# Rebalancing the weight-magnitude sums between ScalarE and VectorE, and rescheduling VectorE's quantisation, scale and second-chunk work in the start-up phase

A Trainium2 kernel in raw Bass, reviewed for correctness before it was run.

## The reference

~~~python
import numpy as np
import jax
import jax.numpy as jnp
def _softmax(x, axis=-1):
    return jax.nn.softmax(x, axis=axis)
def _gelu(x):
    return jax.nn.gelu(x, approximate=True)
def _silu(x):
    return jax.nn.silu(x)
def _sigmoid(x):
    return jax.nn.sigmoid(x)
def _layernorm(x, axis=-1, eps=1e-05):
    m = jnp.mean(x, axis=axis, keepdims=True)
    v = jnp.var(x, axis=axis, keepdims=True)
    return (x - m) / jnp.sqrt(v + eps)
def _scatter_add(tgt, idx, src, axis=0):
    return tgt.at[idx].add(src)
def _segment_sum(src, seg, n):
    return jax.ops.segment_sum(src, seg, n)
kernel_name = 'mk_adaln_ffn_d1_seqx_r4_18b7fc'
def setup_inputs(seed: int=0):
    np.random.seed(seed)
    _w = jnp.asarray
    def _rec_inputs():
        import jax
        import jax.numpy as jnp
        _rk = jax.random.key(seed)
        x = -0.000125 + 0.9999 * jax.random.normal(jax.random.fold_in(_rk, 1), (64, 64, 1024), jnp.float32)
        _lenS = 64 - jax.random.randint(jax.random.fold_in(_rk, 7), (64,), 0, max(1, 64 // 4) + 1, jnp.int32)
        _lenS2 = 64 - jax.random.randint(jax.random.fold_in(_rk, 8), (64,), 0, max(1, 64 // 4) + 1, jnp.int32)
        cond_128 = 0.0061147 + 1.02565 * jax.random.normal(jax.random.fold_in(_rk, 11), (64, 128), jnp.float32)
        return (x, cond_128)
    x, cond_128 = _rec_inputs()
    def _L0_cond_setup():
        import jax, jax.numpy as jnp
        import numpy as np
        K = 8
        T = 1.0
        D_EMBD = 128
        IN_C = 64
        OUT_C = 64
        BS = 32
        H = 1024
        HID = 128
        key = jax.random.key(seed)
        ks = jax.random.split(key, 10)
        s = lambda fan_in: 1.0 / np.sqrt(fan_in)
        return {'x': jax.random.normal(ks[0], (BS, IN_C, H), dtype=jnp.float32), 'embedding': jax.random.normal(ks[1], (BS, D_EMBD), dtype=jnp.float32), 'W0': jax.random.normal(ks[2], (D_EMBD, HID), dtype=jnp.float32) * s(D_EMBD), 'b0': jnp.zeros((HID,), dtype=jnp.float32), 'W1': jax.random.normal(ks[3], (HID, HID), dtype=jnp.float32) * s(HID), 'b1': jnp.zeros((HID,), dtype=jnp.float32), 'W2': jax.random.normal(ks[4], (HID, K), dtype=jnp.float32) * s(HID), 'b2': jnp.zeros((K,), dtype=jnp.float32), 'weight': jax.random.normal(ks[5], (K, OUT_C, IN_C, 1), dtype=jnp.float32) * s(IN_C), 'bias_k': jax.random.normal(ks[6], (K, OUT_C), dtype=jnp.float32) * 0.1}
    _L0_cond_all = _L0_cond_setup()
    _L0_cond_in = {k: v for k, v in _L0_cond_all.items() if k in ('W0', 'b0', 'W1', 'b1', 'W2', 'b2', 'weight', 'bias_k')}
    del _L0_cond_all
    def _L0_ffn_setup():
        import jax, jax.numpy as jnp
        import numpy as np
        EPS = 1e-05
        def _bitlinear(x, w):
            scale = jnp.mean(jnp.abs(w))
            q = jnp.round(jnp.clip(w / (scale + EPS), -1.0, 1.0))
            deq = q * scale
            return x @ deq.T
        key = jax.random.key(seed)
        k1, k2, k3, k4 = jax.random.split(key, 4)
        B, S, H, I = (4, 512, 1024, 2752)
        return {'hidden_states': jax.random.normal(k1, (B, S, H), dtype=jnp.float32), 'w_gate': jax.random.normal(k2, (I, H), dtype=jnp.float32) * 0.02, 'w_up': jax.random.normal(k3, (I, H), dtype=jnp.float32) * 0.02, 'w_down': jax.random.normal(k4, (H, I), dtype=jnp.float32) * 0.02}
    _L0_ffn_all = _L0_ffn_setup()
    _L0_ffn_in = {k: v for k, v in _L0_ffn_all.items() if k in ('w_gate', 'w_up', 'w_down')}
    del _L0_ffn_all
    return {'x': x, 'cond_128': cond_128, 'L0_cond_W0': _L0_cond_in['W0'], 'L0_cond_b0': _L0_cond_in['b0'], 'L0_cond_W1': _L0_cond_in['W1'], 'L0_cond_b1': _L0_cond_in['b1'], 'L0_cond_W2': _L0_cond_in['W2'], 'L0_cond_b2': _L0_cond_in['b2'], 'L0_cond_weight': _L0_cond_in['weight'], 'L0_cond_bias_k': _L0_cond_in['bias_k'], 'L0_ffn_w_gate': _L0_ffn_in['w_gate'], 'L0_ffn_w_up': _L0_ffn_in['w_up'], 'L0_ffn_w_down': _L0_ffn_in['w_down']}
def reference(x, cond_128, L0_cond_W0, L0_cond_b0, L0_cond_W1, L0_cond_b1, L0_cond_W2, L0_cond_b2, L0_cond_weight, L0_cond_bias_k, L0_ffn_w_gate, L0_ffn_w_up, L0_ffn_w_down):
    import jax
    import jax.numpy as jnp
    def _L0_cond_ref(x, embedding, W0, b0, W1, b1, W2, b2, weight, bias_k):
        import jax, jax.numpy as jnp
        import numpy as np
        K = 8
        T = 1.0
        D_EMBD = 128
        IN_C = 64
        OUT_C = 64
        BS = 32
        H = 1024
        HID = 128
        h = jax.nn.gelu(embedding @ W0 + b0, approximate=False)
        h = jax.nn.gelu(h @ W1 + b1, approximate=False)
        att = jax.nn.softmax((h @ W2 + b2) / T, axis=-1)
        agg_w = jnp.einsum('bk,koi->boi', att, weight[..., 0])
        agg_b = att @ bias_k
        out = jnp.einsum('boi,bih->boh', agg_w, x) + agg_b[:, :, None]
        return out
    def _L0_ffn_ref(hidden_states, w_gate, w_up, w_down):
        import jax, jax.numpy as jnp
        import numpy as np
        EPS = 1e-05
        def _bitlinear(x, w):
            scale = jnp.mean(jnp.abs(w))
            q = jnp.round(jnp.clip(w / (scale + EPS), -1.0, 1.0))
            deq = q * scale
            return x @ deq.T
        gate = _bitlinear(hidden_states, w_gate)
        up = _bitlinear(hidden_states, w_up)
        inter = gate * up
        out = _bitlinear(inter, w_down)
        return out
    x = x + _L0_ffn_ref(_L0_cond_ref(x, cond_128, L0_cond_W0, L0_cond_b0, L0_cond_W1, L0_cond_b1, L0_cond_W2, L0_cond_b2, L0_cond_weight, L0_cond_bias_k), L0_ffn_w_gate, L0_ffn_w_up, L0_ffn_w_down)
    return x
_drawn_inputs = setup_inputs
def setup_inputs(seed=0):
    import zlib
    import numpy as np
    out = dict(_drawn_inputs(seed))
    spreads = {'L0_cond_b0': (0.0, 0.8), 'L0_cond_b1': (0.0, 2.0), 'L0_cond_b2': (0.0, 2.0)}
    factors = {'cond_128': 7.162,
     'L0_cond_W0': 6.831,
     'L0_cond_W1': 6.348,
     'L0_cond_W2': 6.016,
     'L0_cond_weight': 2.848,
     'L0_cond_bias_k': 8.0,
     'L0_ffn_w_gate': 2.936,
     'L0_ffn_w_up': 2.809,
     'L0_ffn_w_down': 2.813}
    for name, (base, spread) in spreads.items():
        noise = np.random.default_rng([zlib.crc32(name.encode()), seed]).standard_normal(out[name].shape)
        drawn = base * np.exp(spread * noise) if base else spread * noise
        out[name] = jnp.asarray(drawn.astype(out[name].dtype))
    for name, factor in factors.items():
        out[name] = (out[name] * factor).astype(out[name].dtype)
    return out
~~~

## The kernel before

This version passed the check below.

Parts that the change does not touch are left out, as marked.

~~~python
import concourse.bass as bass
from concourse import mybir
from contextlib import ExitStack
def adaln_ternary_ffn(nc: bass.Bass, x, cond, w0, b0, w1, b1, w2, b2, wk, bias_k, w_gate, w_up, w_down, out):
    f32, bf16, f16, f8, i32 = (mybir.dt.float32, mybir.dt.bfloat16, mybir.dt.float16,
                               mybir.dt.float8e4, mybir.dt.int32)
    ALU, ACT, AX = mybir.AluOpType, mybir.ActivationFunctionType, mybir.AxisListType
    P = 128
    B, C, H = x.shape
    F = w_gate.shape[0]
    NK = wk.shape[0]
    EPS = 1e-5
    TOK = 512
    NT = TOK // P
    NC = B * C // TOK
    BC = TOK // C
    KH = H // P
    FT = F // P
    FR = F - FT * P
    assert FR == 64 and C == 64
    GU = 2 * FT + 1
    UP = FT + 1
    HB = H // TOK
    DN = NT * HB
    OO = P // NK
    OG = C // OO
    CT = 1024
    DP = -(-F // CT)
    L1_LOG = 14
    PROD = 2.0 ** -15
    EXPONENT = 0x7F800000
    NG, ND = FT + 1, KH * DP
    NQ = 2 * NG + ND
    tiles = []
    for w, order in ((w_gate, range(NG)), (w_up, [FT, *range(FT)])):
        for f in order:
            rows = min(P, F - f * P)
            tiles.append((w[f * P:f * P + rows, :], rows, H))
    for r in range(KH):
        for m in range(DP):
            cols = min(CT, F - m * CT)
            tiles.append((w_down[r * P:(r + 1) * P, m * CT:m * CT + cols], P, cols))
    SLOTS = ([("xr", t) for t in range(4)] + [("raw", 0)], [("wd", i) for i in range(5)],
             [("wu", i) for i in range(5)], [("inter", i) for i in range(3, 10)], [("ys", i) for i in range(4)])
    base, wd, wu, it, yy = SLOTS
    loads = []
    loads += [(n, True, True, s) for n, s in enumerate(wd + base + it + wu)]
    loads += [(NG + m, True, False, s) for m, s in zip((19, 20, 21), wd)]
    held = wd[3:] + base + wd[:3] + yy + [("prod", 0)] + it[3:]
    loads += [(NG + m, True, True, s) for m, s in zip([*range(4, 19), *range(4)], held)]
    loads += [(NG + m, False, True, s) for m, s in zip((19, 20, 21), held)]
    HOLD = 9
    loads += [(2 * NG + n, True, False, (base[1:] + wd[:3])[i % 7]) for i, n in enumerate(range(HOLD, ND))]
    last = yy + [base[4], base[3], base[1], base[2], base[0]]
    loads += [(2 * NG + n, True, True, s) for n, s in enumerate(last)]
    loads += [(2 * NG + n, False, True, last[(n - HOLD) % HOLD]) for n in range(HOLD, ND)]
    def hidden(n):
        return n if n < NG else (n - 1) % NG
    summed = [e for e, (n, s, _, _) in enumerate(loads) if s]
    q_load = {n: e for e, (n, _, q, _) in enumerate(loads) if q}
    assert len(summed) == NQ and sorted(q_load) == list(range(NQ))
    SCD = 3
    SUM_DVE = (0, 1, 7, 10, 17, 19, 21)
    on_act = [i not in SUM_DVE if i < NG else i % 4 != 1 if i < 2 * NG else
              i % 3 != 1 if i < 2 * NG + 12 else i % 3 == 1 for i in range(NQ)]
    def sum_count(i):
        return on_act[i], sum(on_act[k] == on_act[i] for k in range(i + 1))
    order0 = [("T", 0)]
    nt, ns = 1, NG
    def extend(what, first, count):
        order0.extend((what, first + i) for i in range(count))
        return first + count
    for f in range(FT):
        order0.append(("G", f))
        if f < 11:
            ns = extend("S", ns, 1 if f == 0 else 3 if f == 9 else 2)
        if f == 10:
            order0.append(("M", 1))
        elif f == 11:
            order0.append(("W", 1))
        nt = extend("T", nt, 1 if f == 10 else 0 if f == 11 else 2)
        if f >= 15:
            ns = extend("S", ns, 2)
    for u in range(UP):
        order0.append(("U", u))
        ns = extend("S", ns, min(4, NQ - ns))
        if u == 2:
            order0.append(("M", 2))
        if u == 3:
            order0.append(("W", 2))
        nt = extend("T", nt, min(1 if u < 4 else 1 + u % 2, (2 * NG if u < 4 else NQ) - nt))
    assert nt == NQ and ns == NQ
    ctx = ExitStack()
    with ctx:
        def sb(name, shape, dt):
            return ctx.enter_context(nc.sbuf_tensor(name, shape, dt))
        def sem(name):
            return ctx.enter_context(nc.semaphore(name))
        wgT = sb("wgT", [P, KH, FT * P], f8)
        wuT = sb("wuT", [P, KH, FT * P], f8)
        wrT = sb("wrT", [P, KH, 2 * FR], f8)
        wdT = sb("wdT", [P, FT + 1, H], f8)
        inter = sb("inter", [P, FT, TOK], f32)
        inter_r = sb("inter_r", [P, TOK], f16)
        yp = sb("yp", [P, KH, 2, TOK], f16)
        ys = sb("ys", [P, KH, TOK], f32)
        xa = sb("xa", [P, NT, H], f32)
        xr = sb("xr", [P, NT, H], f32)
        aT = sb("aT", [P, B // 2, C], f32)
        ablk = sb("ablk", [P, NT, P], f32)
        bprod = sb("bprod", [NK, TOK], f32)
        bbc = sb("bbc", [P, TOK], f32)
        prod = sb("prod", [P, 2, TOK], f32)
        g_r = sb("g_r", [P, TOK], f32)
        hi_r = sb("hi_r", [P, TOK], f16)
        ab = sb("ab", [P, 2, TOK], bf16)
        l1 = sb("l1", [P, TOK], bf16)
        p2 = sb("p2", [P, TOK], f32)
        p2b = l1[0:1, :]
        scl = bbc
        raw5 = sb("raw5", [P, CT], f32)
        NM = 4
        msk = sb("msk", [P, NM, CT], f8)
        gts = [ab[:, :, :].rearrange("p a n -> p (a n)"), bbc[:, :].bitcast(bf16)]
        junk = msk[:, :, :].rearrange("p m n -> p (m n)").bitcast(bf16)
        identb = sb("identb", [P, P], bf16)
        onesb = sb("onesb", [P, P], bf16)
        ones = sb("ones", [P, P], f32)
        attT = sb("attT", [NK, B], f32)
        biask = sb("biask", [NK, C], f32)
        wsum = sb("wsum", [P, ND], f32)
        tot = sb("tot", [P, 3], f32)
        mean = sb("mean", [P, 3], f32)
        thr = sb("thr", [P, 3], f32)
        nthr = sb("nthr", [P, 3], f32)
        kk = sb("kk", [P, 3], f32)
        p2t = sb("p2t", [P, NT], f32)
        osc = sb("osc", [P, NT], f32)
        def slot(which, i):
            if which == "xr":
                return xr[:, i, :]
            if which == "raw":
                return raw5[:, :]
            if which == "prod":
                return prod[:, :, :].rearrange("p a n -> p (a n)")
            if which == "inter":
                return inter[:, 2 * i:2 * i + 2, :].rearrange("p a n -> p (a n)")
            if which == "ys":
                return ys[:, 2 * i:2 * i + 2, :].rearrange("p a n -> p (a n)")
            w = {"wu": wuT, "wd": wdT}[which][:, :, :].rearrange("p a n -> p (a n)")
            return w[:, i * 4 * CT:(i + 1) * 4 * CT].bitcast(f32)
        def raw(e):
            n, _, _, s = loads[e]
            return slot(*s)[0:tiles[n][1], 0:tiles[n][2]]
        def part(f, i):
            return inter[:, f, :].bitcast(f16)[:, i * TOK:(i + 1) * TOK]
        def early(n):
            return inter[:, n, :]
        w0_sb, w1_sb = early(0)[:, 0:P], early(0)[:, P:2 * P]
        w2_sb = early(0)[:, 2 * P:2 * P + NK]
        b0_sb, b1_sb = early(0)[:, 272:273], early(0)[:, 273:274]
        b2_sb = early(0)[0:B, 280:280 + NK]
        lg = early(0)[0:B, 290:290 + NK]
        ex = early(0)[0:B, 300:300 + NK]
# ... lines 165 to 184 left out
        ps = [ctx.enter_context(nc.psum_tensor(f"ps{i}", [P, TOK], f32)) for i in range(8)]
        GUB, DNB, YB = ps[0:4], ps[4:6], ps[6:8]
        psb = [p[:, :].bitcast(bf16) for p in ps]
        ps8 = [p[:, :].bitcast(f8) for p in ps]
        def quantised(n):
            rows, cols = tiles[n][1:]
            src, buf = raw(q_load[n]), msk[0:rows, n % NM, :]
            both = cols // (2 * P) * 2 * P
            parts = [(src[:, 0:both].rearrange("p (i c) -> p i c", i=2),
# ... lines 194 to 253 left out
        s_o = sem("s_o")
        s_kk = sem("s_kk")
        s_turn_pe, s_turn_pool = sem("s_turn_pe"), sem("s_turn_pool")
        s_st = [sem(f"s_st{t}") for t in range(NT)]
# ... lines 258 to 261 left out
        def _(sp):
            small = {
                1: (s_cond, ((cond_sb, cond), (w0_sb, w0), (b0_sb, b0[:, None]))),
                2: (s_cond2, ((w1_sb, w1), (b1_sb, b1[:, None]), (w2_sb, w2),
                              (b2_sb, b2[None, :].broadcast_to([B, NK])))),
                3: (s_cond3, ((biask[:, :], bias_k),
                              (wk_sb[:, :, 0, :], wk.rearrange("k (a g) i z -> (k a) g (i z)", g=OG)),
# ... lines 269 to 278 left out
            for e, (n, _, _, s) in enumerate(loads):
# ... lines 280 to 284 left out
                if s in last_in:
                    n0, _, quant, _ = loads[last_in[s]]
                    if quant:
                        sp.wait_ge(s_q, n0 + 1)
                    else:
                        act, count = sum_count(summed.index(last_in[s]))
                        sp.wait_ge(s_sum_act if act else s_sum_dve, count)
                elif s[0] == "ys":
                    sp.wait_ge(s_yhi, KH)
# ... lines 294 to 312 left out
        def _(pool):
# ... lines 314 to 323 left out
            def next_chunk(c):
                nc.gpsimd.tensor_tensor(
                    bprod[:, :].rearrange("k (b o) -> k b o", o=C),
                    attT[:, bass.ds(c * BC, BC)].unsqueeze(2).broadcast_to([NK, BC, C]),
                    biask[:, :].unsqueeze(1).broadcast_to([NK, BC, C]), ALU.mult).then_inc(s_bprod, 1)
                if isinstance(c, int) and c == 0:
                    return
                for h in range(2):
                    pool.wait_ge(s_bprod if h == 0 else s_ablk, c + 1 if h == 0 else 2 * c + 1)
                    pool.sem_inc(s_turn_pool, 1)
                    block_diagonal(nc.gpsimd, c, h)
# ... lines 335 to 338 left out
            for k in range(SCD, KH):
                nc.gpsimd.tensor_tensor(ys[:, k, :], ys[:, k, :], scl[:, :], ALU.mult).then_inc(s_yscp, 1)
            for n in range(1, NQ, 2):
                m = min(n // NG, 2)
                raw_arrived(pool, q_load[n])
# ... lines 344 to 350 left out
                nc.gpsimd.tensor_scalar(gts[n // 2 % 2][0:rows, 0:cols], raw(q_load[n]),
                                        thr[0:rows, m:m + 1], None, ALU.is_gt).then_inc(s_gt, 1)
            def chunk(c):
                pool.wait_ge(s_y, KH * c + KH)
# ... lines 355 to 361 left out
        def _(pe):
# ... lines 363 to 387 left out
            def agg_b(c):
# ... lines 389 to 391 left out
                mm(YB[1][:, :], ones[0:NK, :], bprod[:, :]).then_inc(s_bb, 1)
            def conv(c, k):
                if k == 0:
                    pe.wait_ge(s_x, 16 * (c + 1))
# ... lines 396 to 411 left out
            def total(m):
                pe.wait_ge(s_tot, m + 1)
                pe.wait_ge(s_sum_act, sum(on_act[:(NG, 2 * NG, NQ)[m]]))
                if m == 0:
                    pe.wait_ge(s_pos, 1)
                else:
                    pe.wait_ge(s_mean, m)
                mm(YB[0][:, 0:1], ones[:, :], tot[:, m:m + 1]).then_inc(s_totm, 1)
            def transpose(n):
# ... lines 421 to 426 left out
                width = both + cols % (2 * P)
                buf = msk[0:rows, n % NM, :].bitcast(bf16)
                for q in range(0, width, P):
                    w = min(P, width - q)
# ... lines 431 to 435 left out
            def group(c, j):
                if j < 4:
                    if isinstance(c, int) and c == 0:
                        pe.wait_ge(s_aggv, 2 * (OG + j + 1))
                    else:
                        pe.wait_ge(s_uv, UP * c)
                elif j - 4 < FT:
                    pe.wait_ge(s_gv, FT * c + j - 3)
                else:
                    pe.wait_ge(s_uv, UP * c + j - 3 - FT)
                waited(c)
                for k in range(KH):
# ... lines 448 to 452 left out
                    elif j == FT:
                        w = wrT[:, k, :]
                    else:
                        w = wuT[:, k, (j - UP) * P:(j - UP + 1) * P]
                    for i in range(2):
                        last = mm(GUB[j % 4][:, :], w, yp[:, k, i, :], start=(k + i == 0), stop=(k == KH - 1 and i == 1))
                last.then_inc(s_gu, 1)
            def down(c, d):
# ... lines 461 to 463 left out
                elif isinstance(c, int) and c == 0:
                    pe.wait_ge(s_te, NQ)
                else:
                    pe.wait_ge(s_o, DN * c)
                cols = slice(n * TOK, (n + 1) * TOK)
                if d == 0:
                    pe.wait_ge(s_ulo, UP * c + 1)
                waited(c)
                mm(DNB[d % 2][:, :], inter_r[:, t * P:(t + 1) * P], wdT[:, FT, cols], start=True, stop=False)
                for f in range(FT):
                    if d == 0:
                        pe.wait_ge(s_ulo, UP * c + f + 2)
                        waited(c)
                    for i in range(2):
# ... lines 478 to 488 left out
            for k in range(KH):
                conv(0, k)
                if k % 2:
                    agg_w(1, k // 2)
            norms(0)
            norms_T(0)
            total(0)
            for what, n in order0:
                if what == "T":
                    transpose(n)
                elif what == "W":
                    total(n)
                elif what == "G":
                    if n == 0:
                        pe.wait_ge(s_te, 1)
                    else:
                        pe.wait_ge(s_te, n + 1)
                    group(0, n)
                elif what == "U":
                    pe.wait_ge(s_te, NG + n + 1)
                    group(0, FT + n)
                    if n == UP - 3:
                        agg_b(1)
            for k in range(KH):
                conv(1, k)
            downs(0, True)
            def chunk(c, more):
                for j in range(GU):
                    group(c, j)
                    if more and j == UP + 9:
                        agg_b(c + 1)
                    if more and j - UP - 11 in range(KH):
                        conv(c + 1, j - UP - 11)
                downs(c, more)
            with pe.Fori(1, NC - 1) as c:
# ... lines 524 to 526 left out
        def _(act):
# ... lines 528 to 534 left out
            def hi_y(c, k):
                if isinstance(c, int) and c == 0 and k >= SCD:
                    act.wait_ge(s_yscp, k - SCD + 1)
                else:
                    act.wait_ge(s_ysc, KH * c + k + 1 - (0 if isinstance(c, int) and c == 0 else KH - SCD))
                nc.scalar.copy(yp[:, k, 0, :], ys[:, k, :]).then_inc(s_yhi, 1)
            def residual(c, t):
                act.wait_ge(s_x, 16 * (c + 1))
                if isinstance(c, int) and c == 0:
                    act.wait_ge(s_q, 1 + max(n for n, e in q_load.items() if loads[e][3] == ("xr", t)))
                else:
                    act.wait_ge(s_st[t], 16 * HB * c)
                nc.scalar.copy(xr[:, t, :], xa[:, t, :]).then_inc(s_xr, 1)
            def raw_sum(i):
                e = summed[i]
                n = loads[e][0]
                rows, col = tiles[n][1], hidden(n) if n < 2 * NG else n - 2 * NG
                if i == NG or i == 2 * NG:
                    act.wait_ge(s_tot, i // NG)
                raw_arrived(act, e)
                a, bufs = sum_count(i)[1], 2 if i < NG else 1
                if a > bufs:
                    act.wait_ge(s_sum_act, a - bufs)
                dst = junk[:, a % 2 * CT:(a % 2 + 1) * CT] if i < NG else g_r[:, :].bitcast(bf16)
                nc.scalar.activation(dst[0:rows, 0:tiles[n][2]], raw(e), ACT.Abs,
                                     accum_out=wsum[0:rows, col:col + 1]).then_inc(s_sum_act, 1)
            act.wait_ge(s_pe, 2)
            nc.scalar.activation(h1, ps[1][:, 0:B], ACT.Gelu, bias=b0_sb).then_inc(s_ca, 1)
            act.wait_ge(s_pe, 3)
            nc.scalar.activation(h2, ps[2][:, 0:B], ACT.Gelu, bias=b1_sb).then_inc(s_ca, 1)
            act.wait_ge(s_cv, 3)
            nc.scalar.activation(ex, lg, ACT.Exp, bias=nmx, accum_out=esum).then_inc(s_ca, 1)
            for n in (2, 3):
                raw_sum(n)
            def copy_T(n):
                act.wait_ge(s_t, n + 1)
                bank = ps8[4 + n % 2]
                pairs = bank[:, 0:KH * P].rearrange("p (q f i) -> p i q f", f=P, i=2)
                def blocks(dst):
                    return dst.rearrange("p (i q) f -> p i q f", i=2)
                if n < 2 * NG:
                    f = hidden(n)
                    if f < FT:
                        dst = (wgT, wuT)[n // NG][:, :, f * P:(f + 1) * P]
                    else:
                        dst = wrT[:, :, (n // NG) * FR:(n // NG + 1) * FR]
                    rows = tiles[n][1]
                    nc.scalar.copy(blocks(dst), pairs[:, :, :, 0:rows], saturate=False).then_inc(s_te, 1)
                    return
                r, m = divmod(n - 2 * NG, DP)
                f0, nf = m * (CT // P), min(CT // P, FT - m * (CT // P))
                last = nc.scalar.copy(blocks(wdT[:, f0:f0 + nf // 2 * 2, r * P:(r + 1) * P]),
                                      pairs[:, :, 0:nf // 2, :], saturate=False)
                if f0 + nf == FT:
                    nc.scalar.copy(wdT[:, FT - 1, r * P:(r + 1) * P], pairs[:, 0, nf // 2, :], saturate=False)
                    for h in range(2):
                        last = nc.scalar.copy(wdT[h * FR:(h + 1) * FR, FT, r * P:(r + 1) * P],
                                              pairs[0:FR, 0, nf // 2 + 1, :], saturate=False)
                last.then_inc(s_te, 1)
            for k, n in enumerate((4, 5, 6, 8, 9, 11, 12, 13)):
                raw_sum(n)
                magnitudes(0, k)
            for n, tiles_y in ((14, ()), (15, ()), (16, (0, 1)), (18, (2, 3, 4)), (20, (5, 6, 7))):
                raw_sum(n)
                for k in tiles_y:
                    hi_y(0, k)
            copy_T(0)
            def gate(c, f):
                act.wait_ge(s_gu, GU * c + f + 1)
                if f == 0 and not (isinstance(c, int) and c == 0):
                    act.wait_ge(s_dn, DN * c)
                if isinstance(c, int) and c == 0:
                    for n, e in q_load.items():
                        if loads[e][3] == ("inter", f // 2):
                            act.wait_ge(s_q, n + 1)
                nc.scalar.copy(inter[:, f, :], GUB[f % 4][:, :]).then_inc(s_gv, 1)
            def up(c, u):
                if u == 0:
                    act.wait_ge(s_gu, GU * c + FT + 1)
                    if isinstance(c, int) and c == 0:
                        before = [n for what, n in order0[:order0.index(("U", 0))] if what == "S"]
                        act.wait_ge(s_sum_act, sum(on_act[:max(before) + 1]))
                    nc.scalar.copy(g_r[C:P, :], GUB[FT % 4][0:C, :]).then_inc(s_gr, 1)
                    act.wait_ge(s_uv, UP * c + 1)
                    nc.scalar.copy(hi_r[C:P, :], prod[C:P, 0, :]).then_inc(s_hir, 1)
                    nc.scalar.copy(inter_r[0:C, :], prod[C:P, 0, :]).then_inc(s_uhi, 1)
                else:
                    act.wait_ge(s_uv, UP * c + u + 1)
                    nc.scalar.copy(part(u - 1, 0), prod[:, u % 2, :]).then_inc(s_uhi, 1)
            for what, n in order0:
                if what == "T" and n:
                    copy_T(n)
                elif what == "G":
                    gate(0, n)
                elif what == "U":
                    up(0, n)
                    if n - 15 in range(NT):
                        residual(0, n - 15)
                elif what == "S" and on_act[n]:
                    raw_sum(n)
            for k in range(KH):
                magnitudes(1, k)
            for k in range(KH):
                hi_y(1, k)
            def chunk(c, more):
                for f in range(FT):
                    gate(c, f)
                    if f - 4 in range(NT):
                        residual(c, f - 4)
                for u in range(UP):
                    up(c, u)
                    if more and u - 12 in range(KH):
# ... lines 647 to 654 left out
        def _(dve):
            V = nc.vector
            def raw_sum(i):
                e = summed[i]
                n = loads[e][0]
                rows, col = tiles[n][1], hidden(n) if n < 2 * NG else n - 2 * NG
                raw_arrived(dve, e)
                V.tensor_reduce(wsum[0:rows, col:col + 1], raw(e), AX.X, ALU.add,
# ... lines 663 to 671 left out
            dve.wait_ge(s_cv, 4)
            V.tensor_scalar(att, ex, rsum, None, ALU.mult).then_inc(s_cv, 1)
            V.tensor_reduce(mask, ident.rearrange("p (k o) -> p o k", o=OO), AX.X, ALU.add).then_inc(s_cv, 1)
            dve.wait_ge(s_cv, 5)
# ... lines 676 to 682 left out
            for h in range(2):
                V.tensor_tensor(attd[:, h, :, :],
                                attrT[:, h * B // 2:(h + 1) * B // 2].unsqueeze(1).broadcast_to([P, OO, B // 2]),
                                mask.unsqueeze(2).broadcast_to([P, OO, B // 2]), ALU.mult).then_inc(s_cv, 1)
            for g in range(OG):
                dve.wait_ge(s_agg, g + 1)
                agg_copy(0, g)
                if g < 2:
                    raw_sum(g)
            dve.wait_ge(s_aggv, 2 * OG)
            for h in range(2):
                block_diagonal(V, 0, h)
            def agg_b(c):
                dve.wait_ge(s_bb, c + 1)
                V.tensor_copy(bbc[:, :], YB[1][:, :]).then_inc(s_bbv, 1)
            def conv(c, k):
                dve.wait_ge(s_y, KH * c + k + 1)
                if k == 0:
# ... lines 701 to 709 left out
            def add_l1(c, k):
                dve.wait_ge(s_abs, KH * c + k + 1)
                if k == 0:
                    if not (isinstance(c, int) and c == 0):
                        dve.wait_ge(s_norm, c)
                    V.tensor_copy(l1[:, :], ab[:, 0, :]).then_inc(s_l1, 1)
                else:
                    dve.wait_ge(s_l1, KH * c + k)
                    V.tensor_tensor(l1[:, :], l1[:, :], ab[:, k % 2, :], ALU.add).then_inc(s_l1, 1)
            def scales(c):
                dve.wait_ge(s_norm, c + 1)
                V.tensor_scalar(p2[:, :], YB[0][:, :], 2.0 ** -60, None, ALU.max).then_inc(s_pos, 1)
                dve.wait_ge(s_pos, c + 1)
                V.tensor_scalar(p2[:, :].bitcast(i32), p2[:, :].bitcast(i32), EXPONENT, None,
                                ALU.bitwise_and).then_inc(s_p2, 1)
                dve.wait_ge(s_p2, c + 1)
                V.tensor_scalar(scl[:, :].bitcast(i32), p2[:, :].bitcast(i32), -1.0,
                                float((2 * 127 + L1_LOG) << 23), ALU.mult, ALU.add).then_inc(s_scl, 1)
                V.tensor_copy(p2b[:, :], p2[0:1, :]).then_inc(s_p2b, 1)
                dve.wait_ge(s_scl, c + 1)
            def scale_y(c, k):
                V.tensor_tensor(ys[:, k, :], ys[:, k, :], scl[:, :], ALU.mult).then_inc(s_ysc, 1)
            def split_y(c, k):
                dve.wait_ge(s_yhi, KH * c + k + 1)
                V.tensor_tensor(yp[:, k, 1, :], ys[:, k, :], yp[:, k, 0, :], ALU.subtract).then_inc(s_ylo, 1)
            def out_scales(c):
                dve.wait_ge(s_p2T, c + 1)
                V.tensor_copy(p2t[:, :], YB[1][:, 0:NT]).then_inc(s_p2v, 1)
            def out_scales2(c):
                dve.wait_ge(s_p2v, c + 1)
                dve.wait_ge(s_kk, 3)
                V.scalar_tensor_tensor(osc[:, :], p2t[:, :], kk[:, 2:3], p2t[:, :],
                                       ALU.mult, ALU.mult).then_inc(s_osc, 1)
            def partition_sums(m, n):
                i = (NG, 2 * NG, NQ)[m]
                dve.wait_ge(s_sum_act, sum(on_act[:i]))
                dve.wait_ge(s_sum_dve, i - sum(on_act[:i]))
                V.tensor_reduce(tot[:, m:m + 1], wsum[:, 0:n], AX.X, ALU.add).then_inc(s_tot, 1)
            def threshold(m):
                dve.wait_ge(s_totm, m + 1)
                V.tensor_scalar(mean[:, m:m + 1], YB[0][:, 0:1], 1.0 / (F * H), None, ALU.mult).then_inc(s_mean, 1)
                dve.wait_ge(s_mean, m + 1)
                V.tensor_scalar(nthr[:, m:m + 1], mean[:, m:m + 1], EPS, -0.5, ALU.add, ALU.mult)
                V.tensor_scalar(thr[:, m:m + 1], mean[:, m:m + 1], EPS, 0.5, ALU.add, ALU.mult).then_inc(s_thr, 1)
                dve.wait_ge(s_thr, m + 1)
            def quantise(n):
                m, e = min(n // NG, 2), q_load[n]
                rows = tiles[n][1]
                if n % 2 == 0:
                    raw_arrived(dve, e)
                    if n >= NM:
                        dve.wait_ge(s_t, n - NM + 1)
                    for src, gt, _ in quantised(n):
                        last = V.tensor_scalar(gt, src, thr[0:rows, m:m + 1], None, ALU.is_gt, saturate=False)
                    last.then_inc(s_gtv, 1)
                    dve.wait_ge(s_gtv, n // 2 + 1)
                else:
                    dve.wait_ge(s_gt, (n + 1) // 2)
                    if n >= NM:
                        dve.wait_ge(s_t, n - NM + 1)
                for src, gt, dst in quantised(n):
                    last = V.scalar_tensor_tensor(dst, src, nthr[0:rows, m:m + 1], gt, ALU.is_lt, ALU.subtract,
                                                  saturate=False)
                last.then_inc(s_q, 1)
            def product(c, u):
                dve.wait_ge(s_gu, GU * c + FT + u + 1)
                if u >= 2:
                    dve.wait_ge(s_uhi, UP * c + u - 1)
                    dve.wait_ge(s_ulo, UP * c + u - 1)
                elif not (isinstance(c, int) and c == 0):
                    dve.wait_ge(s_uhi, UP * c)
                    dve.wait_ge(s_ulo, UP * c)
                bank = GUB[(FT + u) % 4]
                if u == 0:
                    dve.wait_ge(s_gr, c + 1)
                    V.scalar_tensor_tensor(prod[C:P, 0, :], bank[C:P, :], PROD, g_r[C:P, :],
                                           ALU.mult, ALU.mult).then_inc(s_uv, 1)
                else:
                    dve.wait_ge(s_gv, FT * c + u)
                    V.scalar_tensor_tensor(prod[:, u % 2, :], bank[:, :], PROD, inter[:, u - 1, :],
                                           ALU.mult, ALU.mult).then_inc(s_uv, 1)
            def split(c, u):
                if u == 0:
                    dve.wait_ge(s_hir, c + 1)
                    dve.wait_ge(s_uhi, UP * c + 1)
                    if not (isinstance(c, int) and c == 0):
                        dve.wait_ge(s_dn, DN * c)
                    V.tensor_tensor(inter_r[C:P, :], prod[C:P, 0, :], hi_r[C:P, :], ALU.subtract).then_inc(s_ulo, 1)
                else:
                    dve.wait_ge(s_uhi, UP * c + u + 1)
                    V.tensor_tensor(part(u - 1, 1), prod[:, u % 2, :], part(u - 1, 0),
                                    ALU.subtract).then_inc(s_ulo, 1)
            def output(c, d):
                t, n = d // HB, d % HB
                dve.wait_ge(s_dn, DN * c + d + 1)
                if n == 0:
                    dve.wait_ge(s_xr, NT * c + t + 1)
                cols = slice(n * TOK, (n + 1) * TOK)
                V.scalar_tensor_tensor(xr[:, t, cols], DNB[d % 2][:, :], osc[:, t:t + 1], xr[:, t, cols],
                                       ALU.mult, ALU.add).then_inc(s_o, 1)
            agg_b(0)
            for k in range(KH):
                conv(0, k)
                if k in (2, 4, 6, 7):
                    g = (k - 1) // 2
                    dve.wait_ge(s_agg, OG + g + 1)
                    agg_copy(1, g)
                if k in (3, 5):
                    raw_sum(7 if k == 3 else 10)
            scales(0)
            for k in range(SCD):
                scale_y(0, k)
            for n, tiles_y in ((17, (0, 1, 2)), (19, (3,)), (21, ())):
                raw_sum(n)
                for k in tiles_y:
                    split_y(0, k)
            partition_sums(0, NG)
            split_y(0, 4)
            threshold(0)
            quantise(0)
            for k in range(5, KH):
                split_y(0, k)
            out_scales(0)
            for n in range(1, NM):
                quantise(n)
            ends = (NG, 2 * NG, NQ)
            for what, n in order0:
                if what == "T" and n + NM not in range(ends[min(n // NG, 2)], ends[min(n // NG, 2)] + NM):
                    quantise(n + NM)
                if what == "S" and not on_act[n]:
                    raw_sum(n)
                if what == "M":
                    partition_sums(n, (NG, ND)[n - 1])
                    threshold(n)
                    for i in range(NM):
                        quantise(n * NG + i)
                if what == "U":
                    if n == UP - 2:
                        agg_b(1)
                    product(0, n)
                    if n >= 1:
                        split(0, n - 1)
            split(0, UP - 1)
            V.tensor_scalar(kk[:, 0:1], mean[:, 0:1], -(2.0 ** -(2 * L1_LOG)) / PROD, None, ALU.mult).then_inc(s_kk, 1)
            dve.wait_ge(s_kk, 1)
            V.tensor_tensor(kk[:, 1:2], kk[:, 0:1], mean[:, 1:2], ALU.mult).then_inc(s_kk, 1)
            dve.wait_ge(s_kk, 2)
            V.tensor_tensor(kk[:, 2:3], kk[:, 1:2], mean[:, 2:3], ALU.mult).then_inc(s_kk, 1)
            out_scales2(0)
            for k in range(KH):
                conv(1, k)
            def outputs(c, more):
                output(c, 0)
                if more:
                    scales(c + 1)
                    for k in range(KH):
                        scale_y(c + 1, k)
                for d in range(1, DN):
                    output(c, d)
                    if more:
                        split_y(c + 1, d - 1)
                if more:
                    split_y(c + 1, KH - 1)
                    out_scales(c + 1)
                    out_scales2(c + 1)
            outputs(0, True)
            def chunk(c, more):
                for u in range(UP):
                    product(c, u)
                    if u >= 1:
                        split(c, u - 1)
                    if more and u == 11:
                        agg_b(c + 1)
                    if more and u - 12 in range(KH):
                        conv(c + 1, u - 12)
                split(c, UP - 1)
                outputs(c, more)
            with dve.Fori(1, NC - 1) as c:
                chunk(c, True)
            chunk(NC - 1, False)
_INS = ['x', 'cond_128', 'L0_cond_W0', 'L0_cond_b0', 'L0_cond_W1', 'L0_cond_b1', 'L0_cond_W2', 'L0_cond_b2',
        'L0_cond_weight', 'L0_cond_bias_k', 'L0_ffn_w_gate', 'L0_ffn_w_up', 'L0_ffn_w_down']
_OUTS = [((64, 64, 1024), 'float32')]
def kernel(**inputs):
    import numpy as _np
    import concourse.bacc as _bacc
    from concourse import mybir as _mybir
    from concourse.bass_utils import run_bass_kernel_spmd as _run
    nc = _bacc.Bacc("TRN2", target_bir_lowering=False, num_devices=1)
    arrays, args = {}, []
    for name in _INS:
        a = _np.ascontiguousarray(inputs[name])
        arrays[f"in_{name}_dram"] = a
        args.append(nc.dram_tensor(f"in_{name}_dram", a.shape, _mybir.dt.from_np(a.dtype), kind="ExternalInput").ap())
    for i, (shape, dtype) in enumerate(_OUTS):
        dt = _mybir.dt.from_np(_np.dtype(dtype))
        args.append(nc.dram_tensor(f"out_{i}_dram", shape, dt, kind="ExternalOutput").ap())
# ... lines 907 to 910 left out
~~~

## The change

The change shortens VectorE's critical path while the ternary weights are summed, quantised and transposed alongside the first token chunk. Gate sum 19 and more of the final down-weight sums move to ScalarE. The wait for the threshold of matrices 1 and 2 moves to the place where TensorE computes the total (`"W"`), and the first quantised tiles are spread over new `"Q"` entries, so that for matrix 2 up-projection products can run in between. The scalar weight scales are computed half-way through the up loop, and the first evacuation of the next chunk's conv moves ahead of the last split.

~~~diff
--- before.py
+++ after.py
@@ -59,13 +59,14 @@
     summed = [e for e, (n, s, _, _) in enumerate(loads) if s]
     q_load = {n: e for e, (n, _, q, _) in enumerate(loads) if q}
     assert len(summed) == NQ and sorted(q_load) == list(range(NQ))
     SCD = 3
-    SUM_DVE = (0, 1, 7, 10, 17, 19, 21)
+    SUM_DVE = (0, 1, 7, 10, 17, 21)
     on_act = [i not in SUM_DVE if i < NG else i % 4 != 1 if i < 2 * NG else
-              i % 3 != 1 if i < 2 * NG + 12 else i % 3 == 1 for i in range(NQ)]
+              i % 3 != 1 if i < 2 * NG + 12 else i % 2 == 0 for i in range(NQ)]
     def sum_count(i):
         return on_act[i], sum(on_act[k] == on_act[i] for k in range(i + 1))
+    NM = 4
     order0 = [("T", 0)]
     nt, ns = 1, NG
     def extend(what, first, count):
         order0.extend((what, first + i) for i in range(count))
@@ -77,8 +78,9 @@
         if f == 10:
             order0.append(("M", 1))
         elif f == 11:
             order0.append(("W", 1))
+            extend("Q", NG + 1, NM - 1)
         nt = extend("T", nt, 1 if f == 10 else 0 if f == 11 else 2)
         if f >= 15:
             ns = extend("S", ns, 2)
     for u in range(UP):
@@ -87,8 +89,10 @@
         if u == 2:
             order0.append(("M", 2))
         if u == 3:
             order0.append(("W", 2))
+        if u == 4:
+            extend("Q", 2 * NG + 1, NM - 1)
         nt = extend("T", nt, min(1 if u < 4 else 1 + u % 2, (2 * NG if u < 4 else NQ) - nt))
     assert nt == NQ and ns == NQ
     ctx = ExitStack()
     with ctx:
@@ -118,9 +122,8 @@
         p2 = sb("p2", [P, TOK], f32)
         p2b = l1[0:1, :]
         scl = bbc
         raw5 = sb("raw5", [P, CT], f32)
-        NM = 4
         msk = sb("msk", [P, NM, CT], f8)
         gts = [ab[:, :, :].rearrange("p a n -> p (a n)"), bbc[:, :].bitcast(bf16)]
         junk = msk[:, :, :].rearrange("p m n -> p (m n)").bitcast(bf16)
         identb = sb("identb", [P, P], bf16)
@@ -593,9 +596,9 @@
                 last.then_inc(s_te, 1)
             for k, n in enumerate((4, 5, 6, 8, 9, 11, 12, 13)):
                 raw_sum(n)
                 magnitudes(0, k)
-            for n, tiles_y in ((14, ()), (15, ()), (16, (0, 1)), (18, (2, 3, 4)), (20, (5, 6, 7))):
+            for n, tiles_y in ((14, ()), (15, ()), (16, (0, 1)), (18, (2, 3)), (19, ()), (20, (4, 5, 6, 7))):
                 raw_sum(n)
                 for k in tiles_y:
                     hi_y(0, k)
             copy_T(0)
@@ -770,8 +773,14 @@
                 for src, gt, dst in quantised(n):
                     last = V.scalar_tensor_tensor(dst, src, nthr[0:rows, m:m + 1], gt, ALU.is_lt, ALU.subtract,
                                                   saturate=False)
                 last.then_inc(s_q, 1)
+            def weight_scales():
+                V.tensor_scalar(kk[:, 0:1], mean[:, 0:1], -(2.0 ** -(2 * L1_LOG)) / PROD, None, ALU.mult).then_inc(s_kk, 1)
+                dve.wait_ge(s_kk, 1)
+                V.tensor_tensor(kk[:, 1:2], kk[:, 0:1], mean[:, 1:2], ALU.mult).then_inc(s_kk, 1)
+                dve.wait_ge(s_kk, 2)
+                V.tensor_tensor(kk[:, 2:3], kk[:, 1:2], mean[:, 2:3], ALU.mult).then_inc(s_kk, 1)
             def product(c, u):
                 dve.wait_ge(s_gu, GU * c + FT + u + 1)
                 if u >= 2:
                     dve.wait_ge(s_uhi, UP * c + u - 1)
@@ -818,12 +827,12 @@
                     raw_sum(7 if k == 3 else 10)
             scales(0)
             for k in range(SCD):
                 scale_y(0, k)
-            for n, tiles_y in ((17, (0, 1, 2)), (19, (3,)), (21, ())):
-                raw_sum(n)
-                for k in tiles_y:
-                    split_y(0, k)
+            raw_sum(17)
+            for k in range(4):
+                split_y(0, k)
+            raw_sum(21)
             partition_sums(0, NG)
             split_y(0, 4)
             threshold(0)
             quantise(0)
@@ -839,25 +848,25 @@
                 if what == "S" and not on_act[n]:
                     raw_sum(n)
                 if what == "M":
                     partition_sums(n, (NG, ND)[n - 1])
+                if what == "W":
                     threshold(n)
-                    for i in range(NM):
-                        quantise(n * NG + i)
+                    quantise(n * NG)
+                if what == "Q":
+                    quantise(n)
                 if what == "U":
                     if n == UP - 2:
                         agg_b(1)
                     product(0, n)
                     if n >= 1:
                         split(0, n - 1)
+                    if n == UP // 2:
+                        weight_scales()
+                        out_scales2(0)
+            conv(1, 0)
             split(0, UP - 1)
-            V.tensor_scalar(kk[:, 0:1], mean[:, 0:1], -(2.0 ** -(2 * L1_LOG)) / PROD, None, ALU.mult).then_inc(s_kk, 1)
-            dve.wait_ge(s_kk, 1)
-            V.tensor_tensor(kk[:, 1:2], kk[:, 0:1], mean[:, 1:2], ALU.mult).then_inc(s_kk, 1)
-            dve.wait_ge(s_kk, 2)
-            V.tensor_tensor(kk[:, 2:3], kk[:, 1:2], mean[:, 2:3], ALU.mult).then_inc(s_kk, 1)
-            out_scales2(0)
-            for k in range(KH):
+            for k in range(1, KH):
                 conv(1, k)
             def outputs(c, more):
                 output(c, 0)
                 if more:
~~~

## The check

The check is the build for the chip, then a run in the instruction-level simulator with its race detector on. The run must end, and the outputs must be finite and agree with the reference within bounds. The ways it can end:

A. it passes
B. a data race: two accesses to the same memory (SBUF, PSUM or DRAM) that nothing orders, a PSUM bank conflict among them
C. a semaphore race: a wait that different increments can meet, or an increment or clear that is not ordered with a wait and can change what the wait sees
D. deadlock or hang: instructions wait on each other for ever, whether the build finds the cycle, the simulator stops, or the run times out
E. NaN or inf turns up in an output or on the way
F. wrong values: finite, but they differ from the reference by more than the check allows
G. a read of memory that was never written or still holds another tile's data, or an access out of bounds
H. the build refuses the kernel: no space, an operand or instruction that the hardware rules do not allow, or a check of the builder such as low-precision accumulation
I. the chip stops the program with an error

## The review, before the run

Constants: NG=22, ND=24, NQ=68, FT=21, UP=22, KH=8, NM=4.

**Schedule construction.** `extend("Q", NG + 1, NM - 1)` appends Q23..25, and the later call appends Q45..47. Their return values are dropped, so `nt` and `ns` are untouched and both asserts hold as before. `NM` is now defined before its first use. PE and ACT match neither `"Q"` nor `"M"`, so their order0 walk keeps its shape. On ACT only the set of sums differs.

**Quantise order.** T18..21 and T40..43 still skip.
- Matrix 1: M1, T21 (skipped), W1, Q23..25 gives the same VectorE sequence as before.
- Matrix 2: `partition_sums(2)`, product 3, split 2, threshold 2, quantise 44, product 4, split 3, quantise 45..47, then 48 at T44.

`s_q` therefore still rises in tile order to 68.

**Deadlock around W2.** This is the largest reorder.
- Product 3 needs `s_gu`≥25 (PE's U3, before W2), `s_uhi`≥2 and `s_ulo`≥2 (split 1 was at U2).
- `threshold(2)` needs PE's `total(2)`, which needs `s_tot`≥3 and every ACT sum. ACT's last sum, 66, precedes its copy_T(42) and up 3.
- PE's T44 needs `s_q`≥45, and quantise 44 depends on nothing after W2.
- Product 4 needs PE's U4, which asks `s_te`≥27 and `s_uv`≥1.
- Quantise 47 needs `s_t`≥44, and T43 precedes U4 on PE.

No cycle found.

**Sum split.**
- Gate: VectorE runs 0, 1, 7, 10, 17, 21 (6); ACT runs the other 16 in ascending order, with 19 between 18 and 20. `partition_sums(0)` waits for 16 and 6.
- Tail 56..67: ACT takes the evens and VectorE the odds. `sum_count` and `sum(on_act[...])` derive every visible wait from the same list.

Sums 22 and 44 stay on ACT, so its `s_tot` guards before rewriting `wsum` survive.

**Slot reuse.** Load 68 (xr1) waits for sum 58, which ACT runs at U0. Load 66 waits for 54, 67 for 53, 69 for 52, all earlier. Load 70 waits `s_q`≥44, reached by T39. Sum 56 reads wd1 and 57 reads wd2. The first `wdT` write, copy_T(44), follows quantise 44 and hence all sums.

**ACT scratch.** Sum 56 now overwrites `g_r` right after `up(0,0)`. That function waits `s_uv`≥1, so product 0 has read `g_r`. Successive sums wait `a - bufs`.

**hi/lo split.** `hi_y(0,4)` moves after sum 20. `split_y(0,3)` needs only `s_yhi`≥4, met before sums 19 and 20. `split_y(0,4)` comes after `partition_sums(0)`, which already waits for sum 20.

**Scales at U11.** All three `mean` columns exist after W2. The `s_kk` waits chain the dependent VectorE operations. The Trainium skill's VectorE page says program order alone does not make a same-engine read-after-write safe, so those waits matter, and they moved along with the code. `p2t` was filled by `out_scales(0)`. `osc` is first read in `output(0,0)`, after PE waited for later `s_ulo` increments.

**PSUM.** `threshold(2)` reads YB[0]. PE next writes that bank in conv(1,0), after T44 has waited on quantise 44, which follows that read. `agg_b(1)` on YB[1] is unmoved.

**Least trusted place:** `conv(1, 0)` before `split(0, UP - 1)`, since part of conv's body is not shown. PE issues conv(1,*) before downs(0), so `s_y`≥9 does not need the last split. Even an `add_l1` inside it would wait on ACT magnitudes, which follow up 21, and that needs only product 21. The steady loop already runs conv(c+1,0) before many splits. ys is free: quantise 67 is done at U17, and both ACT's and Pool's reads of it have been waited for. split 21 then needs only `s_uhi`≥22, and PE's later convs wait at most on VectorE evacuations.

**Numerics.** Only the engine doing each fp32 absolute sum changes; the scale formula is identical.

Remaining risk is a hidden hard-coded sum count or arrival wait.

A 0.89, B 0.03, C 0.01, D 0.04, E 0.005, F 0.015, G 0.005, H 0.004, I 0.001

Forecast: A.

## The result

The version passed the check.

## An earlier try

An earlier version of this change failed with a data race:

~~~text
RaceCondition: Single-core race (core 0)
WRITE(ys) without proper synchronization with prior op READ(ys) which is Pool instruction #43, but this WRITE is only synchronized with Pool instructions through #42. The current op is SDMA packets on HWDGE queue of SP (qSPDynamicHW) engines 0,1,2,3,4,5,6,7,8,9,10,11,12,13,14,15 (#85 on engine 0).
Prior Instruction I-468 :  PL TensorScalarPtr wait:S[s_q]>=44 out=[dt.bfloat16@bbc_set:[[1024, 128], [1, 1024]]] in=[dt.float32@ys_set+3072:[[4096, 128], [1, 1024]], dt.float32@thr_set+2:[[3, 128], [1, 1]]] op0=AluOpType.is_gt reverse0=False op1=AluOpType.bypass reverse1=False apply_transpose=False is_tensor_scalar_addr=False is_scalar_tensor_tensor=False is_tensor_tensor_scan=False negate_second_output=False  update:S[s_gt]++1
Current Instruction I-193 :  SP DMACopy wait:S[s_q]>=48 out=[dt.float32@ys_set+3072:[[4096, 128], [1, 1024]]] in=[dt.float32@in_L0_ffn_w_down_dram_set+1409024:[[2752, 128], [1, 1024]]] queue=qSPDynamicHW mode=Copy oob_is_err=True cce_op=AluOpType.bypass single_packet=False ant_dge_precooked=True  update:S[s_raw_ys3]+=16
~~~

From that version to this one:

~~~diff
--- before.py
+++ after.py
@@ -84,20 +84,20 @@
         if f >= 15:
             ns = extend("S", ns, 2)
     for u in range(UP):
         order0.append(("U", u))
         ns = extend("S", ns, min(4, NQ - ns))
         if u == 2:
             order0.append(("M", 2))
         if u == 3:
             order0.append(("W", 2))
-        if u in (4, 5):
-            extend("Q", 2 * NG + 2 * u - 7, 2 if u == 4 else 1)
+        if u == 4:
+            extend("Q", 2 * NG + 1, NM - 1)
         nt = extend("T", nt, min(1 if u < 4 else 1 + u % 2, (2 * NG if u < 4 else NQ) - nt))
     assert nt == NQ and ns == NQ
     ctx = ExitStack()
     with ctx:
         def sb(name, shape, dt):
             return ctx.enter_context(nc.sbuf_tensor(name, shape, dt))
         def sem(name):
             return ctx.enter_context(nc.semaphore(name))
         wgT = sb("wgT", [P, KH, FT * P], f8)
~~~

## Which parts matter

Each of these was run through the same check:

- the change without its part at lines 843 to 859 (from `threshold(n)`) of the kernel before: passed the check

## Why

**Tile order of `s_q`.** The earlier try decides this place. `s_q` is one running count that stands for tile numbers. SP's reload waits with `sp.wait_ge(s_q, n0 + 1)`, which means that tile n0 is quantised if VectorE quantises tiles in ascending order.

Slot ys 3 shows it. `last = yy + ...` puts tile 2·NG+3 = 47 there for quantising, and tile 56 is loaded into it later. In the race report, the source offset 1409024 = 4 · 128 · 2752 is row block 4, column block 0 of `w_down`. That is tile 44 + 12 = 56. Its wait, `S[s_q]>=48`, means "tile 47 is quantised".

The earlier try put Q45 and Q46 at u == 4 and Q47 at u == 5. Between them stood T44 of u == 4, whose VectorE branch runs `quantise(n + NM)`, that is `quantise(48)`. The count ran 44→45, 45→46, 46→47, 48→48, 47→49.

So the 48th increment came from tile 48. Tile 48 is even and does not wait for `s_gt`. Nothing then ordered Pool's `is_gt` read of tile 47 in ys before the DMA into ys. The report agrees: the write was ordered only through Pool #42, and the read was #43.

In this version `extend("Q", 2 * NG + 1, NM - 1)` stands before the `nt = extend("T", ...)` of u == 4. The order is 45, 46, 47, 48. Tile 47 is odd, so `dve.wait_ge(s_gt, (n + 1) // 2)` waits for 24, the Pool comparison of that same tile. Only then does `last.then_inc(s_q, 1)` make 48. The chain runs Pool, `s_gt`, VectorE, `s_q`, SP. The diff between the two versions is this one placement.

**First down tiles against TensorE.** `quantise(47)` waits `s_t` ≥ 44, which T43 supplies. In `order0` T43 follows W2 at u == 3 and precedes U4, so PE does not need tile 47 to reach it. T44 comes after U4 and follows Q45..47 on VectorE too.

**Sum ownership.** `on_act` names the engine of every sum, and `sum_count` and `partition_sums` count from it. ACT's explicit gate list gained 19 when `SUM_DVE` lost it, and VectorE's explicit `raw_sum(19)` went away. Had only one of these been edited, a sum would be missing, done twice or counted for the wrong engine, and the counts taken from `on_act` would no longer match the work (not run).

**Scales half-way.** `weight_scales()` at U11 follows W2, so all three columns of `mean` exist. The waits on `s_kk` 1, 2 and 3 moved with the operations.

**`conv(1, 0)` before `split(0, UP - 1)`.** The visible part waits on `s_y`; PE calls its `conv(1, k)`, whose increment is not printed, before `downs(0, True)`. The passing run covers the part of `conv` not printed.

**What the ablation adds.** Without lines 843 to 859 the kernel also passed. There the Q entries sit unread in `order0`, threshold and four quantises stay under `"M"`, and scales and conv keep their old places. So the sum rebalancing and the extended list hold without the VectorE reorder.

**Not settled.** The scale move and the conv move were not run alone. No run shows whether the version is faster.

## On a chip

The pass says nothing of timing on a chip, and no chip run is shown. The Trainium skill's page "VectorE: DVE Perf Modes" reports that a same-engine read-after-write with no semaphore can read stale data on trn2; the moved `kk` chain keeps its `s_kk` waits in the code, so that hazard is addressed there.

## The review in hindsight

The forecast was right. The deciding step was "quantise 45..47, then 48 at T44", with its conclusion that "`s_q` therefore still rises in tile order to 68". The earlier try broke exactly that property and raced.

The real flaw is that the review stated the order without tracing the later reloads that depend on it. Its slot-reuse paragraph stops at load 70. The loads after that reuse the `last` slots and wait on `s_q` counts of 45 and above, through `sp.wait_ge(s_q, n0 + 1)`. Counts 46 to 48 among them are the ones that the new Q45..47 entries supply. Following ys 3 from tile 47 to tile 56 would have shown why the three Q entries must stand before T44.

The review instead put the least trust in `conv(1, 0)`. The passing run agrees with its conclusion there, but the nearest known failure lay in the interleaving of Q and T entries.

## What to carry to other kernels

When a change moves work items in a schedule list, write out the order of increments on each counting semaphore that stands for an item number. If one item overtakes another, a wait for count n + 1 no longer means that item n is done, and a buffer can be refilled under a reader on another engine. Look for items issued implicitly, such as one issued NM places ahead by another entry, since a new explicit entry for a lower-numbered item placed after it runs out of order. Then follow each slot whose wait uses an affected count to its next load.
